# Moving the digit decoding and the norm finishing one phase later on the Vector engine, with matching reordering on the Scalar and Pool engines

A Trainium2 kernel in raw Bass, reviewed for correctness before it was run.

## The reference

~~~python
import numpy as np
import jax
import jax.numpy as jnp
def _softmax(x, axis=-1):
    return jax.nn.softmax(x, axis=axis)
def _gelu(x):
    return jax.nn.gelu(x, approximate=True)
def _silu(x):
    return jax.nn.silu(x)
def _sigmoid(x):
    return jax.nn.sigmoid(x)
def _layernorm(x, axis=-1, eps=1e-05):
    m = jnp.mean(x, axis=axis, keepdims=True)
    v = jnp.var(x, axis=axis, keepdims=True)
    return (x - m) / jnp.sqrt(v + eps)
def _scatter_add(tgt, idx, src, axis=0):
    return tgt.at[idx].add(src)
def _segment_sum(src, seg, n):
    return jax.ops.segment_sum(src, seg, n)
kernel_name = 'mk_audio_tower_d1_tok_aud1d512_r4_067c72'
def setup_inputs(seed: int=0):
    np.random.seed(seed)
    _w = jnp.asarray
    def _rec_inputs():
        import jax
        import jax.numpy as jnp
        _rk = jax.random.key(seed)
        x = 0.000214012 + 1.00007 * jax.random.normal(jax.random.fold_in(_rk, 1), (32, 40000), jnp.float32)
        return x
    x = _rec_inputs()
    def _L0_tok_setup():
        import jax, jax.numpy as jnp
        import numpy as np
        HOP = 128
        def _dct_ortho_basis(n):
            k = np.arange(n)[:, None].astype(np.float64)
            t = np.arange(n)[None, :].astype(np.float64)
            D = np.cos(np.pi * (2.0 * t + 1.0) * k / (2.0 * n))
            scale = np.full((n, 1), np.sqrt(2.0 / n))
            scale[0, 0] = np.sqrt(1.0 / n)
            return jnp.asarray((scale * D).astype(np.float32))
        key = jax.random.key(seed)
        x = jax.random.normal(key, (32, 262000), dtype=jnp.float32)
        return {'x': x}
    _L0_tok_all = _L0_tok_setup()
    _L0_tok_in = {k: v for k, v in _L0_tok_all.items() if k in ()}
    del _L0_tok_all
    def _L0_attn_setup():
        import jax, jax.numpy as jnp
        import numpy as np
        key = jax.random.key(seed)
        x = jax.random.normal(key, (8, 1024, 128), dtype=jnp.float32)
        return {'x': x}
    _L0_attn_all = _L0_attn_setup()
    _L0_attn_in = {k: v for k, v in _L0_attn_all.items() if k in ()}
    del _L0_attn_all
    def _L0_ffn_setup():
        import jax, jax.numpy as jnp
        import numpy as np
        B, S, D, O = (1, 512, 128, 128)
        H, QD, K, PK = (8, 64, 16, 64)
        N = PK * PK
        HALF = QD // 2
        def _l2norm(x):
            n = jnp.sqrt(jnp.sum(x * x, axis=-1, keepdims=True))
            return x / jnp.maximum(n, 1e-12)
        key = jax.random.key(seed)
        ks = jax.random.split(key, 9)
        return {'hidden_states': jax.random.normal(ks[0], (B, S, D), jnp.float32), 'Wq': jax.random.normal(ks[1], (H * QD, D), jnp.float32) * 0.02, 'bq': jnp.zeros((H * QD,), jnp.float32), 'ln_g': jnp.ones((QD,), jnp.float32), 'ln_b': jnp.zeros((QD,), jnp.float32), 'keys0': jax.random.normal(ks[2], (PK, HALF), jnp.float32) * 0.02, 'keys1': jax.random.normal(ks[3], (PK, HALF), jnp.float32) * 0.02, 'expert_down': jax.random.normal(ks[4], (N, D), jnp.float32) * 0.02, 'expert_up': jax.random.normal(ks[5], (N, O), jnp.float32) * 0.02}
    _L0_ffn_all = _L0_ffn_setup()
    _L0_ffn_in = {k: v for k, v in _L0_ffn_all.items() if k in ('Wq', 'bq', 'ln_g', 'ln_b', 'keys0', 'keys1', 'expert_down', 'expert_up')}
    del _L0_ffn_all
    return {'x': x, 'L0_ffn_Wq': _L0_ffn_in['Wq'], 'L0_ffn_bq': _L0_ffn_in['bq'], 'L0_ffn_ln_g': _L0_ffn_in['ln_g'], 'L0_ffn_ln_b': _L0_ffn_in['ln_b'], 'L0_ffn_keys0': _L0_ffn_in['keys0'], 'L0_ffn_keys1': _L0_ffn_in['keys1'], 'L0_ffn_expert_down': _L0_ffn_in['expert_down'], 'L0_ffn_expert_up': _L0_ffn_in['expert_up']}
def reference(x, L0_ffn_Wq, L0_ffn_bq, L0_ffn_ln_g, L0_ffn_ln_b, L0_ffn_keys0, L0_ffn_keys1, L0_ffn_expert_down, L0_ffn_expert_up):
    import jax
    import jax.numpy as jnp
    def _L0_tok_ref(x):
        import jax, jax.numpy as jnp
        import numpy as np
        HOP = 128
        def _dct_ortho_basis(n):
            k = np.arange(n)[:, None].astype(np.float64)
            t = np.arange(n)[None, :].astype(np.float64)
            D = np.cos(np.pi * (2.0 * t + 1.0) * k / (2.0 * n))
            scale = np.full((n, 1), np.sqrt(2.0 / n))
            scale[0, 0] = np.sqrt(1.0 / n)
            return jnp.asarray((scale * D).astype(np.float32))
        x_len = x.shape[-1]
        pad_len = HOP - x_len % HOP
        x = jnp.pad(x, [(0, 0)] * (x.ndim - 1) + [(0, pad_len)])
        n_frames = x.shape[-1] // HOP
        frames = x.reshape(x.shape[:-1] + (n_frames, HOP))
        D = _dct_ortho_basis(HOP)
        return jnp.einsum('bfh,kh->bfk', frames, D)
    def _L0_attn_ref(x):
        import jax, jax.numpy as jnp
        import numpy as np
        scores = jnp.einsum('bnd,bmd->bnm', x, x)
        attn = jax.nn.softmax(scores, axis=2)
        return jnp.einsum('bnm,bmd->bnd', attn, x)
    def _L0_ffn_ref(hidden_states, Wq, bq, ln_g, ln_b, keys0, keys1, expert_down, expert_up):
        import jax, jax.numpy as jnp
        import numpy as np
        B, S, D, O = (1, 512, 128, 128)
        H, QD, K, PK = (8, 64, 16, 64)
        N = PK * PK
        HALF = QD // 2
        def _l2norm(x):
            n = jnp.sqrt(jnp.sum(x * x, axis=-1, keepdims=True))
            return x / jnp.maximum(n, 1e-12)
        b, s, d = hidden_states.shape
        q = (hidden_states @ Wq.T + bq).reshape(b, s, H, QD)
        mu = jnp.mean(q, axis=-1, keepdims=True)
        var = jnp.mean((q - mu) ** 2, axis=-1, keepdims=True)
        q = (q - mu) / jnp.sqrt(var + 1e-05) * ln_g + ln_b
        q0, q1 = (q[..., :HALF], q[..., HALF:])
        s0 = jnp.einsum('bshq,eq->bshe', _l2norm(q0), _l2norm(keys0))
        s1 = jnp.einsum('bshq,eq->bshe', _l2norm(q1), _l2norm(keys1))
        sc0, ix0 = jax.lax.top_k(s0, K)
        sc1, ix1 = jax.lax.top_k(s1, K)
        cs = (sc0[..., :, None] + sc1[..., None, :]).reshape(b, s, H, K * K)
        ci = (ix0[..., :, None] + ix1[..., None, :]).reshape(b, s, H, K * K)
        fs, pos = jax.lax.top_k(cs, K)
        fi = jnp.take_along_axis(ci, pos, axis=-1)
        w = jax.nn.softmax(fs, axis=-1)
        down = expert_down[fi]
        up = expert_up[fi]
        inner = jnp.einsum('bsd,bshkd->bshk', hidden_states, down)
        act = jax.nn.gelu(inner, approximate=False)
        out = jnp.einsum('bshk,bshko->bso', act * w, up)
        return out
    h = _L0_tok_ref(x)
    h = h + _L0_attn_ref(_layernorm(h, axis=-1))
    h = h + _L0_ffn_ref(_layernorm(h, axis=-1), L0_ffn_Wq, L0_ffn_bq, L0_ffn_ln_g, L0_ffn_ln_b, L0_ffn_keys0, L0_ffn_keys1, L0_ffn_expert_down, L0_ffn_expert_up)
    return h
_drawn_inputs = setup_inputs
def setup_inputs(seed=0):
    import zlib
    import numpy as np
    out = dict(_drawn_inputs(seed))
    spreads = {'L0_ffn_bq': (0.0, 0.8), 'L0_ffn_ln_g': (1.0, 0.6), 'L0_ffn_ln_b': (0.0, 0.8)}
    factors = {'L0_ffn_Wq': 8.0,
     'L0_ffn_keys0': 8.0,
     'L0_ffn_keys1': 8.0,
     'L0_ffn_expert_down': 8.0,
     'L0_ffn_expert_up': 8.0}
    for name, (base, spread) in spreads.items():
        noise = np.random.default_rng([zlib.crc32(name.encode()), seed]).standard_normal(out[name].shape)
        drawn = base * np.exp(spread * noise) if base else spread * noise
        out[name] = jnp.asarray(drawn.astype(out[name].dtype))
    for name, factor in factors.items():
        out[name] = (out[name] * factor).astype(out[name].dtype)
    return out
~~~

## The kernel before

This version passed the check below.

Parts that the change does not touch are left out, as marked.

~~~python
from contextlib import ExitStack
import numpy as np
import concourse.bass as bass
from concourse import mybir
F32 = mybir.dt.float32
BF16 = mybir.dt.bfloat16
I32 = mybir.dt.int32
U32 = mybir.dt.uint32
ALU = mybir.AluOpType
ACT = mybir.ActivationFunctionType
AX = mybir.AxisListType
D = 128
B, LEN = 32, 40000
NF = LEN // D + 1
TAIL = LEN - (NF - 1) * D
PAIRS = B // 2
PT = 2 * NF
NT = 5
START = [0, 128, 256, 384, PT - 128]
NTILES = PAIRS * NT
CH = [(0, 128), (128, 128), (256, NF - 256)]
H, QD, HALF, KEYS, TOP = 8, 64, 32, 64, 16
CAND = [(0, 1, 16, 0), (1, 1, 8, 16), (2, 2, 5, 24), (4, 4, 3, 34), (8, 8, 1, 46)]
NC = 54
NC8 = 38
FOLD = [(slice(34, 38), 0, 12), (slice(38, 42), 0, 8), (slice(42, 46), 0, 4), (slice(50, 54), 0, 4),
        (slice(46, 50), 1, 4), (slice(32, 34), 1, 12)]
NX, NY = 32, 4
NS = 4
NG, NQ = 4, 32
PICKED = -1000.0
SHIFT = 64.0
BASE = 768.0
RSQRT_MAGIC = float(0x5F3759DF)
RING = [0, 1, 0, 1, 2]
F_USES = [
# ... lines 37 to 39 left out
READ = {"VAR": ("stat_full", 1, 1), "ST0": ("stdT_full", 2, 1), "ST1": ("stdT_full", 2, 2)}
# ... lines 41 to 58 left out
def build(nc, x, Wq, bq, ln_g, ln_b, keys0, keys1, down, up, ident_d, dct_d, indc_d, sel_d, row8_d, sel3_d, out):
    h2_dram = nc.dram_tensor("h2_scratch", [B * NF, D], F32).ap()
    out_rows = out.rearrange("b f d -> (b f) d")
    ctx = ExitStack()
    with ctx:
        def sb(name, shape, dt=F32):
            return ctx.enter_context(nc.sbuf_tensor(name, shape, dt))
        def pb(name, shape):
            return ctx.enter_context(nc.psum_tensor(name, shape, F32))
        def sem(name):
            return ctx.enter_context(nc.semaphore(name))
# ... lines 70 to 80 left out
        WK = sb("WK", [128, 1024])
        bKs = sb("bKs", [81, 1024], BF16)
        WB = sb("WB", [128, 16])
# ... lines 84 to 96 left out
        KB = sb("KB", [128, 256])
        DT = sb("DT", [128, 128])
# ... lines 99 to 104 left out
        E = sb("E", [128, 2, 3, NF])
# ... lines 106 to 160 left out
        WD = sb("WD", [128, 3, 3 * NY, NQ])
        ws = sb("ws", [128, NY, NQ])
        GL = sb("GL", [128, NY, NT, NQ])
        G = sb("G", [128, NY, NQ])
# ... lines 165 to 191 left out
        SC = pb("SC", [128, 1024])
        U = pb("U", [128, 512])
        EB = pb("EB", [128, 512])
        STE = EB[:, 0:256]
        QB = [pb(f"QB{i}", [128, 512]) for i in range(2)]
        FO = QB[1][:, 384:512]
        FB = [pb(f"FB{i}", [128, 512]) for i in range(2)]
# ... lines 199 to 250 left out
        def _(sp):
# ... lines 252 to 261 left out
            loads += [(upR[32 * g:32 * g + 32, :, :], up[0:128, :].rearrange("(x y) d -> x y d", y=NY))
                      for g in range(NG)]
            for dst, src in loads:
                sp.dma_start(dst, src).then_inc(s["loaded"], 16)
# ... lines 266 to 279 left out
            def front(j, t, p):
                if (t, p) == (2, 0):
                    if not isinstance(j, int) or j + 1 < PAIRS:
                        load_x(j + 1)
                if (t, p) in ((2, 1), (2, 2)):
# ... lines 285 to 291 left out
            def slot(k, t, p):
                if p != 3:
                    return
                if exists(k, t, 5):
# ... lines 296 to 299 left out
                    sp.dma_start(out_rows[bass.ds(row + lead, 128 - lead), :],
                                 ofin[lead:128, RING[t], :]).then_inc(out_stored[RING[t]], 16)
                if exists(k, t, 3):
                    n, tt = NT * k + t - 3, (t - 3) % NT
                    kk = k if t >= 3 else k - 1
                    after(sp, s["fin_full"], n - 1)
                    for b in range(2):
                        sp.wait_ge(h2_stored[b], 32 * kk + 32)
                    sp.dma_start(res[:, RING[tt], :], h2_dram[bass.ds(PT * kk + START[tt], 128), :]
                                 ).then_inc(res_full[RING[tt]], 16)
            load_x(0)
            drive(sp, slot, front, lambda t, p: None)
            for i, uses in enumerate((2 * PAIRS, 2 * PAIRS, PAIRS)):
                sp.wait_ge(out_stored[i], 16 * uses + 16)
        @block.tensor
        def _(pe):
# ... lines 316 to 399 left out
            def inner(k):
                pe.wait_ge(s["sraw_full"], NT * k + NT)
                for y in range(NY):
                    at = 160 * y if y < 3 else 512
                    for g in range(NG):
                        w = DT[:, y:128:NY]
                        last = mm(SC[32 * g:32 * g + 32, at:at + 160], w, hidT[:, :, NQ * g:NQ * g + NQ], start=True, stop=True)
                last.then_inc(s["inner_full"], 1)
            def scores(k1, t1):
# ... lines 409 to 429 left out
            def slot(k, t, p):
# ... lines 431 to 436 left out
                if p == 1 and exists(k, t, 3):
                    pe.wait_ge(s["w1_full"], n - 2)
                    less(RING[(t - 3) % NT], 0).then_inc(s["rest1_full"], 1)
                if p == 2 and exists(k, t, 3):
                    pe.wait_ge(s["w2_full"], n - 2)
                    less(RING[(t - 3) % NT], 1).then_inc(s["rest2_full"], 1)
                if p == 3 and exists(k, t, 5):
                    after(pe, s["wd_full"], 4 * (n - 4) + 2 if exists(k, t, 4) else 4 * NTILES)
                    pe.wait_ge(s["gd_full"], n - 4)
                    pe.wait_ge(res_full[RING[t]], 16 * ring_use(k - 1, t) + 16)
                    for y in range(NY):
                        mm(FO, Gd[:, y, :], upR[:, y, :], start=(y == 0), stop=False)
                    mm(FO, ident[:], res[:, RING[t], :], start=False, stop=True).then_inc(s["fo_full"], 1)
                if exists(k, t, 4):
                    buf = RING[(t - 4) % NT]
                    if p == 0:
                        pe.wait_ge(s["alpha_full"], n - 3)
                        pe.wait_ge(s["bw_full"], n - 3)
                    bank = QB[p % 2]
                    after(pe, s["wd_full"], 4 * (n - 4) + p - 1)
                    bwv = bw[:, buf, :, :].rearrange("p s (a g q) -> p s a g q", a=2, g=NG)
                    for u in range(8):
                        for a in range(2):
                            last = mm(bank[:, 48 * u:48 * u + 48], alpha[:, buf, a, :, 8 * p + u],
                                      bwv[:, :, a, :, 8 * p + u], start=(a == 0), stop=(a == 1))
                    last.then_inc(s["quads_full"], 1)
                if p == 3 and exists(k, t, 2):
                    after(pe, s["lo_full"], n - 2)
                    pe.wait_ge(s["y_full"], n - 1)
                    rows(Ye, identb, STE, True).then_inc(s["eb_full"], 1)
                    after(pe, s["w3_full"], n - 2)
                    rows(Yw, ident, U[:, 0:256], False).then_inc(s["st_full"], 1)
# ... lines 469 to 497 left out
        def _(act):
            A = nc.scalar.activation
# ... lines 500 to 516 left out
            def front(j, t, p):
# ... lines 518 to 541 left out
                if (t, p) in ((0, 3), (1, 0)):
                    b = t
                    after(act, s["gl_full"], j - 1)
                    for c, (st, n) in enumerate(CH):
                        name = f"S{b}{c}"
                        bank = f_wait(act, name, j)
                        A(E[0:n, b, c, :], bank[0:n, 0:NF], ACT.Exp, bias=cneg64[0:n, :]).then_inc(s["e_full"], 1)
                if (t, p) == (2, 0):
                    for b in range(2):
                        act.wait_ge(s["h2c_full"], 2 * j + b + 1)
                        squares(ss[1], lambda c, n: h2c[0:n, b, c, :], hid, b, s["ss2_full"])
                    for b in range(2):
                        after(act, h2_stored[b], 32 * j)
                        for c, (st, n) in enumerate(CH):
                            last = A(h2n[0:n, b, c, :], h2c[0:n, b, c, :], ACT.Identity, bias=hcs[0:n, b, c, D:D + 1])
                        last.then_inc(s["h2_full"], 1)
                if (t, p) == (2, 1):
# ... lines 559 to 561 left out
                            last = A(hid[0:n, b, c, :], h2c[0:n, b, c, :], ACT.Copy,
                                     scale=sy[1][0:n, 3 * b + c:3 * b + c + 1])
                        last.then_inc(s["hid_full"], 1)
                if (t, p) == (2, 2):
                    for b in range(2):
                        bank = f_wait(act, f"hT{b}", j)
                        A(hidTn[:, NF * b:NF * b + NF], bank[:, 0:NF], ACT.Copy).then_inc(s["hidTn_full"], 1)
                if (t, p) in ((2, 2), (3, 0)):
                    b = t - 2
                    for c in range(4):
                        bank = f_wait(act, f"P{b}{c}", j)
                        A(sq[:, c, NF * b:NF * b + NF], bank[:, 0:NF], ACT.Square, bias=bqc[:, c:c + 1]
                          ).then_inc(s["sq_full"], 1)
                if (t, p) == (4, 0):
                    act.wait_ge(s["hidTn_full"], 2 * j + 2)
                    A(hidT[:, 0:4, :].rearrange("p t c -> p (t c)"), hidTn[:, 0:512], ACT.Copy)
                    A(hidT[:, 4, :], hidTn[:, START[4]:PT], ACT.Copy).then_inc(s["hidT_full"], 1)
                if (t, p) == (4, 0):
                    bank = f_wait(act, "ST0", j)
                    A(stdT[:, 0:4, :], bank[0:81, :].rearrange("p (t c) -> p t c", t=4), ACT.Copy).then_inc(s["stdT_full"], 1)
                    bank = f_wait(act, "ST1", j)
                    A(stdT[:, 4, :], bank[0:81, 0:128], ACT.Copy).then_inc(s["stdT_full"], 1)
            def slot(k, t, p):
                n = NT * k + t
                if p == 0 and exists(k, t, 3):
                    act.wait_ge(s["eb_full"], n - 2)
                    after(act, s["alpha_full"], n - 3)
                    for c in range(NS):
                        last = A(hi[:, c, :], STE, ACT.Identity, bias=cdig[:, c:c + 1])
                    last.then_inc(s["his_full"], 1)
                if p == 0 and exists(k, t, 2):
                    buf = RING[(t - 2) % NT]
                    act.wait_ge(s["c2_full"], n - 1)
                    after(act, s["zs_full"], n - 2)
                    A(zexp[:], top[:], ACT.Exp).then_inc(s["zexp_full"], 1)
                    after(act, s["y_full"], n - 2)
                    A(m[:], c2[:], ACT.Relu, scale=-1.0, bias=cpick[:]).then_inc(s["m_full"], 1)
                    after(act, s["wz_full"], n - 2)
                    A(wexp[:], cs[:, buf, :, :], ACT.Exp).then_inc(s["wexp_full"], 1)
                if p == 0 and exists(k, t, 3):
                    buf = RING[(t - 3) % NT]
                    act.wait_ge(s["st_full"], n - 2)
                    after(act, s["bw_full"], n - 4)
                    A(wp[:, buf, 0, :], U[:, 0:256], ACT.Copy).then_inc(s["w1_full"], 1)
                if p == 1 and exists(k, t, 5):
                    act.wait_ge(s["g_full"], n - 4)
                    for g in range(NG):
                        r = slice(32 * g, 32 * g + 32)
                        last = A(Gd[r, :, 32 * g:32 * g + 32], G[r, :, :], ACT.Copy)
                    last.then_inc(s["gd_full"], 1)
                if p == 0 and exists(k, t, 1):
                    buf = RING[(t - 1) % NT]
                    act.wait_ge(s["halves_full"], n)
                    after(act, s["ci_full"], n - 1)
                    A(idxf[:], idx[:, buf, :, :], ACT.Identity, bias=cquart[:]).then_inc(s["idxf_full"], 1)
                if p == 0 and t == NT - 1 and exists(k, 0, 0):
                    act.wait_ge(s["inner_full"], k + 1)
                    A(GLn[:, 0:480], SC[:, 0:480], ACT.Gelu)
                    A(GLn[:, 480:640], SC[:, 512:672], ACT.Gelu).then_inc(s["gelu_full"], 1)
                if p == 3 and t == NT - 1 and exists(k, 0, 0):
                    act.wait_ge(s["gelu_full"], k + 1)
                    after(act, s["g_full"], NT * k)
                    A(GL[:].rearrange("p y t q -> p (y t q)"), GLn, ACT.Copy).then_inc(s["gl_full"], 1)
                if p == 1 and exists(k, t, -1):
                    buf = RING[(t + 1) % NT]
                    act.wait_ge(s["scores_full"], n + 2)
                    after(act, s["halves_full"], n)
                    A(sraw[:, buf, :], SC[:], ACT.Copy).then_inc(s["sraw_full"], 1)
                if p == 1 and exists(k, t, 3):
                    act.wait_ge(s["rest1_full"], n - 2)
                    A(wp[:, RING[(t - 3) % NT], 1, :], U[:, 0:256], ACT.Copy).then_inc(s["w2_full"], 1)
                if p == 2 and exists(k, t, 3):
                    act.wait_ge(s["rest2_full"], n - 2)
                    A(wp[:, RING[(t - 3) % NT], 2, :], U[:, 0:256], ACT.Copy).then_inc(s["w3_full"], 1)
                if exists(k, t, 4):
                    act.wait_ge(s["quads_full"], 4 * (n - 4) + p + 1)
                if p == 3 and exists(k, t, 5):
                    buf = RING[t]
                    act.wait_ge(s["fo_full"], n - 4)
                    act.wait_ge(out_stored[buf], 16 * ring_use(k - 1, t) + 16)
                    A(ofin[:, buf, :], FO, ACT.Copy).then_inc(s["fin_full"], 1)
                if exists(k, t, 4):
                    if p == 0:
                        after(act, s["ws_steps"], 2 * (n - 5))
                    blocks = QB[p % 2][:, 0:384].rearrange("p (u s g) -> p s u g", u=8, g=NG)
                    for g in range(NG):
                        r = slice(32 * g, 32 * g + 32)
                        last = A(WD[r, RING[(t - 4) % NT], :, 8 * p:8 * p + 8], blocks[r, :, :, g], ACT.Copy)
                    last.then_inc(s["wd_full"], 1)
            def late(t, p):
# ... lines 652 to 664 left out
        def _(pool):
            tt = nc.gpsimd.tensor_tensor
            def newton(y, xh, a, c, sem_, base, end=None):
                i = 0
                for r in range(3):
                    for o, p0, p1, op in ((a, y, y, ALU.mult), (a, a, xh, ALU.mult), (a, a, c, ALU.add), (end if end is not None and r == 2 else y, y, a, ALU.mult)):
                        if i:
                            pool.wait_ge(sem_, base + i)
                        tt(o, p0, p1, op).then_inc(sem_, 1)
                        i += 1
            def setup():
# ... lines 676 to 685 left out
                nc.gpsimd.memset(cpick[:], PICKED + 1.0)
                for c in range(NS):
                    nc.gpsimd.memset(cdig[:, c:c + 1], BASE - float(NY * NX // NS * c))
                nc.gpsimd.memset(cquart[:], -0.75).then_inc(s["zeroed"], 1)
                pool.wait_ge(s["zeroed"], 2)
# ... lines 691 to 693 left out
            def front(j, t, p):
# ... lines 695 to 700 left out
                if (t, p) == (3, 3):
# ... lines 702 to 713 left out
                    tt(sdr[:].rearrange(by_tile, t=NT), std[:].rearrange(by_tile, t=NT), parts(0)[:, :, 0, :],
                       ALU.subtract).then_inc(s["std_steps"], 1)
                    pool.wait_ge(s["std_steps"], 5 * j + 3)
                    tt(parts(1), thrice(sdr[:]), thrice(one[:]), ALU.mult).then_inc(s["std_steps"], 1)
                    pool.wait_ge(s["std_steps"], 5 * j + 4)
                    tt(sdr[:].rearrange(by_tile, t=NT), sdr[:].rearrange(by_tile, t=NT), parts(1)[:, :, 0, :],
                       ALU.subtract).then_inc(s["std_steps"], 1)
                    pool.wait_ge(s["std_steps"], 5 * j + 5)
                    tt(parts(2), thrice(sdr[:]), thrice(one[:]), ALU.mult).then_inc(s["std_full"], 1)
# ... lines 723 to 729 left out
                    pool.wait_ge(s["nrm_steps"], 4 * j + 2)
                    tt(nw[:], nA[:], nC[:], ALU.add).then_inc(s["nrm_steps"], 1)
                    pool.wait_ge(s["nrm_steps"], 4 * j + 3)
                    tt(n2[:], nw[:], nB[:], ALU.add).then_inc(s["nrm_steps"], 1)
            def cells(dst, v, done):
                halves = v.rearrange("p (h a) r -> p h a r", a=2)
                for i0, ni, nj, off in CAND:
# ... lines 737 to 739 left out
                    a1 = halves[:, :, 1, 0:nj].unsqueeze(2).to_broadcast([128, H, ni, nj])
                    last = tt(o, a0, a1, ALU.add)
                last.then_inc(done, 1)
            def slot(k, t, p):
                n = NT * k + t
                if p == 0 and exists(k, t, 5):
                    pool.wait_ge(s["wd_full"], 4 * (n - 4))
                    wd = WD[:, RING[t], :, :]
                    tt(ws[:], wd[:, 0:NY, :], wd[:, NY:2 * NY, :], ALU.add).then_inc(s["ws_steps"], 1)
                    pool.wait_ge(s["ws_steps"], 2 * (n - 5) + 1)
                    tt(ws[:], ws[:], wd[:, 2 * NY:3 * NY, :], ALU.add).then_inc(s["ws_steps"], 1)
                    pool.wait_ge(s["ws_steps"], 2 * (n - 5) + 2)
                    pool.wait_ge(s["gl_full"], k)
                    tt(G[:], ws[:], GL[:, :, t, :], ALU.mult).then_inc(s["g_full"], 1)
                if p == 0 and exists(k, t, 1):
                    buf = RING[(t - 1) % NT]
                    pool.wait_ge(s["halves_full"], n)
                    kk, t1 = (k, t - 1) if t else (k - 1, NT - 1)
                    pool.wait_ge(s["rn_steps"], 12 * kk + 12)
                    after(pool, s["cs_full"], n - 1)
                    tt(vs[:], vals[:, buf, :, :], rn[:, 16 * t1:16 * t1 + 16].unsqueeze(2).to_broadcast([128, 16, TOP]), ALU.mult
                       ).then_inc(s["vs_full"], 1)
                    pool.wait_ge(s["vs_full"], n)
                    after(pool, s["wexp_full"], n - 2)
                    cells(cs[:, buf, :, :], vs[:], s["cs_full"])
                if p == 0 and t == 0 and exists(k, t, 0):
                    pool.wait_ge(s["seed4_full"], k + 1)
                    newton(y4[:], xh4[:], na[:], c15[:], s["rn_steps"], 12 * k, rn[:])
                if p == 1 and exists(k, t, 1):
                    buf = RING[(t - 1) % NT]
                    if exists(k, t, 3):
                        pool.wait_ge(s["beta_full"], n - 2)
                    pool.wait_ge(s["idxf_full"], n)
                    cells(ci[:, buf, :, :], idxf[:], s["ci_full"])
                if p == 2 and exists(k, t, 2):
                    buf = RING[(t - 2) % NT]
                    pool.wait_ge(s["rz_full"], n - 1)
                    pool.wait_ge(s["wexp_full"], n - 1)
                    tt(wz[:], wexp[:], rz[:].unsqueeze(2).to_broadcast([128, H, NC]), ALU.mult).then_inc(s["wz_full"], 1)
                    pool.wait_ge(s["wz_full"], n - 1)
                    pool.wait_ge(s["m_full"], n - 1)
                    after(pool, s["st_full"], n - 2)
                    for Y, src in ((Yw, wz[:]), (Ye, ci[:, buf, :, :])):
                        last = tt(Y[:].rearrange("p c h -> p h c"), src, m[:], ALU.mult)
                    last.then_inc(s["y_full"], 1)
                if p == 3 and exists(k, t, 3):
                    buf = RING[(t - 3) % NT]
                    pool.wait_ge(s["w3_full"], n - 2)
                    pool.wait_ge(s["beta_full"], n - 2)
                    after(pool, s["quads_full"], 4 * (n - 4))
                    for i in range(3):
                        last = tt(bw[:, buf, NY * i:NY * i + NY, :], beta[:, buf, :, :],
                                  wp[:, buf, i, :].unsqueeze(1).to_broadcast([128, NY, 256]), ALU.mult)
                    last.then_inc(s["bw_full"], 1)
            setup()
            drive(pool, slot, front, lambda t, p: None)
        @block.vector
        def _(dve):
            V = nc.vector
            def seed(x_, xh, y, done):
                V.tensor_scalar(xh, x_, -0.5, None, ALU.mult)
                V.tensor_scalar(y.bitcast(I32), x_.bitcast(I32), -0.5, RSQRT_MAGIC, ALU.mult, ALU.add).then_inc(done, 1)
            def heads(ap, n=QD):
                return ap.rearrange("p (h q) -> p h q", q=n)
            def setup():
# ... lines 805 to 807 left out
                dve.wait_ge(s["kss_part"], 1)
                V.tensor_reduce(kss[:], ksq[:], AX.X, ALU.add).then_inc(s["kss_part"], 1)
                dve.wait_ge(s["kss_part"], 2)
                V.tensor_scalar(kss[:], kss[:], 1e-24, None, ALU.max).then_inc(s["kss_part"], 1)
                dve.wait_ge(s["kss_part"], 3)
                seed(kss[:], kxh[:], ky[:], s["kseed_full"])
                V.tensor_reduce(bmean[:], heads(bqB[:]), AX.X, ALU.add).then_inc(s["bmean_full"], 1)
                dve.wait_ge(s["bmean_full"], 1)
                V.tensor_scalar(bmean[:], bmean[:], 1.0 / QD, None, ALU.mult).then_inc(s["bmean_full"], 1)
                dve.wait_ge(s["bmean_full"], 2)
                V.tensor_tensor(heads(bqB[:]), heads(bqB[:]), bmean[:].unsqueeze(2).to_broadcast([128, H, QD]),
                                ALU.subtract).then_inc(s["bqc_in_full"], 1)
                dve.wait_ge(s["bqc_in_full"], 1)
                V.tensor_tensor(heads(gbq[:]), heads(bqB[:]), gB[:].unsqueeze(1).to_broadcast([128, H, QD]),
# ... lines 822 to 826 left out
                dve.wait_ge(s["bm_half"], 1)
                V.tensor_tensor(Bm[:], Bm[:], bm1[:], ALU.add).then_inc(s["weights_ready"], 1)
                dve.wait_ge(s["wqT_full"], 1)
                V.tensor_reduce(wmean[:], heads(U[:]), AX.X, ALU.add).then_inc(s["wmean_full"], 1)
                dve.wait_ge(s["wmean_full"], 1)
                V.tensor_scalar(wmean[:], wmean[:], 1.0 / QD, None, ALU.mult).then_inc(s["wmean_full"], 1)
                dve.wait_ge(s["wmean_full"], 2)
                V.tensor_tensor(heads(WcT[:]), heads(U[:]), wmean[:].unsqueeze(2).to_broadcast([128, H, QD]),
                                ALU.subtract).then_inc(s["wcT_full"], 1)
                dve.wait_ge(s["wcT_full"], 1)
                V.tensor_tensor(heads(WgT[:]), heads(WcT[:]), gB[:].unsqueeze(1).to_broadcast([128, H, QD]),
                                ALU.mult).then_inc(s["weights_ready"], 1)
                dve.wait_ge(s["knewton"], 12)
                for i in range(4):
                    V.tensor_scalar(kp[:, i, 32 * i:32 * i + 32], kin[:, i % 2, :], ky[:, i % 2:i % 2 + 1], None,
                                    ALU.mult).then_inc(s["kn_full"], 1)
            def row_seed(i, j, done):
                dve.wait_ge((s["ss1_full"], s["ss2_full"])[i], 2 * j + 2)
                V.tensor_scalar(sv[i][:], ss[i][:], 1.0 / D, 1e-5, ALU.mult, ALU.add).then_inc((s["sv1"], s["sv2"])[i], 1)
                dve.wait_ge((s["sv1"], s["sv2"])[i], j + 1)
                seed(sv[i][:], sxh[i][:], sy[i][:], done)
            def front(j, t, p):
                if (t, p) == (0, 1):
                    row_seed(0, j, s["seed1_full"])
                if (t, p) == (1, 3):
                    for b in range(2):
# ... lines 853 to 858 left out
                        for c, (st, n) in enumerate(CH):
                            last = V.scalar_tensor_tensor(out=h2c[0:n, b, c, :], in0=bank[0:n, 129 * c:129 * c + D],
                                                          scalar=rden[0:n, 3 * b + c:3 * b + c + 1], in1=hcs[0:n, b, c, 0:D],
                                                          op0=ALU.mult, op1=ALU.add)
                        last.then_inc(s["h2c_full"], 1)
                if (t, p) == (2, 1):
                    row_seed(1, j, s["seed2_full"])
                if (t, p) == (3, 3):
                    bank = f_wait(dve, "VAR", j)
                    stat = bank[:, 0:40 * NT].rearrange("p (t n) -> p t n", t=NT)
                    V.tensor_scalar(v3[:].rearrange("p (t h) -> p t h", t=NT), stat[:, :, 0:H], 1e-5, None, ALU.add
                                    ).then_inc(s["v3_full"], 1)
                    V.tensor_copy(nA[:].rearrange("p (t n) -> p t n", t=NT), stat[:, :, 8:24])
                    V.tensor_tensor(nB[:].rearrange("p (t n) -> p t n", t=NT), stat[:, :, 24:40],
                                    Bc2[:].unsqueeze(1).to_broadcast([128, NT, 16]), ALU.add).then_inc(s["stat_full"], 1)
                    dve.wait_ge(s["v3_full"], j + 1)
                    seed(v3[:], xh3[:], y3[:], s["seed3_full"])
            def norms(j):
                dve.wait_ge(s["nrm_steps"], 4 * j + 4)
                after(dve, s["rn_steps"], 12 * j)
                V.scalar_tensor_tensor(out=n2[:], in0=nw[:], scalar=1e-7, in1=n2[:], op0=ALU.mult, op1=ALU.max
                                       ).then_inc(s["n2_steps"], 1)
                dve.wait_ge(s["n2_steps"], 2 * j + 1)
                V.scalar_tensor_tensor(out=n2[:].rearrange("p (n a) -> p n a", a=2),
                                       in0=v3[:].unsqueeze(2).to_broadcast([128, 40, 2]), scalar=1e-24,
                                       in1=n2[:].rearrange("p (n a) -> p n a", a=2), op0=ALU.mult, op1=ALU.max
                                       ).then_inc(s["n2_steps"], 1)
                dve.wait_ge(s["n2_steps"], 2 * j + 2)
                seed(n2[:], xh4[:], y4[:], s["seed4_full"])
            def slot(k, t, p):
                n = NT * k + t
                if p == 0 and exists(k, t, 0):
                    dve.wait_ge(s["sraw_full"], n + 1)
                    after(dve, s["cs_full"], n - 1)
                    after(dve, s["idxf_full"], n - 1)
                    V.tensor_copy(mark[:, t:t + 1], ident[:, 0:1])
                if exists(k, t, 0) and p in (1, 2):
                    buf = RING[t]
                    chain = s["top_chain"]
                    raw = [sraw[:, buf, KEYS * i:KEYS * i + KEYS] for i in range(16)]
                    rest = [hrest[:, KEYS * i:KEYS * i + KEYS] for i in range(16)]
                    if p == 1:
                        for i in range(16):
                            V.max(vals[:, buf, i, 0:8], raw[i]).then_inc(chain, 1)
                        for i in range(16):
                            dve.wait_ge(chain, i + 1)
                            V.match_replace(rest[i], vals[:, buf, i, 0:8], raw[i], -1e30).then_inc(chain, 1)
                    else:
                        for i in range(16):
                            dve.wait_ge(chain, 16 + i + 1)
                            V.max(vals[:, buf, i, 8:16], rest[i]).then_inc(chain, 1)
                        for i in range(16):
                            V.max_index(idx[:, buf, i, 0:8], vals[:, buf, i, 0:8], raw[i]).then_inc(chain, 1)
                        for i in range(16):
                            dve.wait_ge(chain, 32 + i + 1)
                            last = V.max_index(idx[:, buf, i, 8:16], vals[:, buf, i, 8:16], rest[i])
                            last.then_inc(chain if i < 15 else s["halves_full"], 1)
                if p == 1:
                    digits, sums = exists(k, t, 3), exists(k, t, 2)
                    old = RING[(t - 3) % NT]
                    if digits:
                        dve.wait_ge(s["his_full"], n - 2)
                        V.scalar_tensor_tensor(out=lo[:], in0=STE, scalar=BASE, in1=hi[:, 0, :], op0=ALU.add, op1=ALU.subtract
                                               ).then_inc(s["lo_full"], 1)
                        after(dve, s["quads_full"], 4 * (n - 4))
                        h8 = hi[:].rearrange("p c (m q) -> p c m q", q=NQ)
                        a8 = alpha[:, old, :, :, :].rearrange("p a (g c x) q -> p c (a g) x q", g=NG, c=NS)
                        for xx in range(NX // NS):
                            last = V.tensor_scalar(a8[:, :, :, xx, :], h8, BASE + float(NY * xx), None, ALU.is_equal)
                        last.then_inc(s["alpha_full"], 1)
                    if digits:
                        after(dve, s["bw_full"], n - 4)
                        dve.wait_ge(s["lo_full"], n - 2)
                        for y in range(NY):
                            last = V.tensor_scalar(beta[:, old, y, :], lo[:], y - 1.5, None, ALU.is_equal)
                        last.then_inc(s["beta_full"], 1)
                    if t == NT - 1 and exists(k, t, -1):
                        norms(k + 1)
                    if sums:
                        dve.wait_ge(s["cand_chain"], 31)
                        dve.sem_clear(s["cand_chain"])
                        dve.wait_ge(s["zexp_full"], n - 1)
                        V.tensor_reduce(zs[:], zexp[:], AX.X, ALU.add).then_inc(s["zs_full"], 1)
                    if sums:
                        dve.wait_ge(s["zs_full"], n - 1)
                        after(dve, s["wz_full"], n - 2)
                        V.reciprocal(rz[:], zs[:]).then_inc(s["rz_full"], 1)
                if p == 3:
                    if exists(k, t, 1):
                        buf = RING[(t - 1) % NT]
                        dve.wait_ge(s["cs_full"], n)
                        after(dve, s["wexp_full"], n - 1)
                        V.tensor_copy(mark[:, NT + t:NT + t + 1], ident[:, 0:1])
                        chain = s["cand_chain"]
                        for h in range(H):
                            V.max(top[:, h, 0:8], cs[:, buf, h, 0:NC8]).then_inc(chain, 1)
                        for h in range(H):
                            dve.wait_ge(chain, h + 1)
                            V.match_replace(crest[:, h, :], top[:, h, 0:8], cs[:, buf, h, :], PICKED).then_inc(chain, 1)
                        for h in range(H):
                            dve.wait_ge(chain, H + h + 1)
                            V.max(top[:, h, 8:16], crest[:, h, :]).then_inc(chain, 1)
# ... lines 961 to 967 left out
            def late(t, p):
                if (t, p) == (0, 2):
# ... lines 970 to 972 left out
                    dve.wait_ge(step, 1)
                    V.tensor_reduce(WB[:], heads(tmpb[:], HALF), AX.X, ALU.add).then_inc(step, 1)
                    dve.wait_ge(step, 2)
                    V.tensor_scalar(WB[:], WB[:], 2.0, None, ALU.mult).then_inc(step, 1)
                    V.tensor_tensor(heads(tmpb[:]), heads(gbq[:]), bB[:].unsqueeze(1).to_broadcast([128, H, QD]), ALU.mult
                                    ).then_inc(step, 1)
                    dve.wait_ge(step, 4)
                    V.tensor_reduce(Bc2[:], heads(tmpb[:], HALF), AX.X, ALU.add).then_inc(step, 1)
                    dve.wait_ge(step, 5)
                    V.tensor_scalar(Bc2[:], Bc2[:], 2.0, None, ALU.mult)
                    V.tensor_tensor(bsq[:], bB[:], bB[:], ALU.mult).then_inc(step, 1)
                    dve.wait_ge(step, 6)
                    V.tensor_reduce(C2[:], heads(bsq[:], HALF), AX.X, ALU.add).then_inc(step, 1)
                    V.tensor_tensor(gsq[:], gcol[:], gcol[:], ALU.mult).then_inc(step, 1)
                    dve.wait_ge(step, 8)
                    V.tensor_scalar(indc[:, :, 8:24], indc[:, :, 8:24], gsq[:], None, ALU.mult).then_inc(step, 1)
                if (t, p) == (1, 0):
                    step = s["bk_steps"]
                    dve.wait_ge(s["wk_psum"], 1)
                    for half in range(2):
# ... lines 993 to 995 left out
                        dve.wait_ge(step, 4 * half + 1)
                        V.tensor_tensor(bkr[:, cols], src, bk[:, 0, cols], ALU.subtract).then_inc(step, 1)
                        dve.wait_ge(step, 4 * half + 2)
                        V.tensor_copy(bk[:, 1, cols], bkr[:, cols]).then_inc(step, 1)
                        dve.wait_ge(step, 4 * half + 3)
                        V.tensor_tensor(bk[:, 2, cols], bkr[:, cols], bk[:, 1, cols], ALU.subtract).then_inc(step, 1)
            setup()
            drive(dve, slot, front, late)
def constants():
    kk = np.arange(D)[:, None].astype(np.float64)
    tt = np.arange(D)[None, :].astype(np.float64)
    basis = np.cos(np.pi * (2.0 * tt + 1.0) * kk / (2.0 * D))
    scale = np.full((D, 1), np.sqrt(2.0 / D))
# ... lines 1009 to 1028 left out
_INS = ["x", "L0_ffn_Wq", "L0_ffn_bq", "L0_ffn_ln_g", "L0_ffn_ln_b", "L0_ffn_keys0", "L0_ffn_keys1",
        "L0_ffn_expert_down", "L0_ffn_expert_up"]
def kernel(**inputs):
# ... lines 1032 to 1035 left out
    for name, a in [(n, inputs[n]) for n in _INS] + list(constants().items()):
        a = np.ascontiguousarray(a)
        arrays[f"in_{name}"] = a
        args.append(nc.dram_tensor(f"in_{name}", a.shape, mybir.dt.from_np(a.dtype), kind="ExternalInput").ap())
    out = nc.dram_tensor("out_0", (B, NF, D), F32, kind="ExternalOutput").ap()
# ... lines 1041 to 1044 left out
~~~

## The change

The change rebalances the four phases of a tile slot. The Vector engine's digit work (`lo`, `alpha`, `beta`) moves from phase 1 into phase 2, between the two `max_index` sweeps, and `norms` follows it. The Scalar engine therefore produces `zexp`, `m`, `wexp`, the first `wp` part and `idxf` before the `hi` digits. The Pool engine no longer holds its `ci` cells back until `beta` is done, so index work can start earlier.

~~~diff
--- before.py
+++ after.py
@@ -582,14 +582,8 @@
                     bank = f_wait(act, "ST1", j)
                     A(stdT[:, 4, :], bank[0:81, 0:128], ACT.Copy).then_inc(s["stdT_full"], 1)
             def slot(k, t, p):
                 n = NT * k + t
-                if p == 0 and exists(k, t, 3):
-                    act.wait_ge(s["eb_full"], n - 2)
-                    after(act, s["alpha_full"], n - 3)
-                    for c in range(NS):
-                        last = A(hi[:, c, :], STE, ACT.Identity, bias=cdig[:, c:c + 1])
-                    last.then_inc(s["his_full"], 1)
                 if p == 0 and exists(k, t, 2):
                     buf = RING[(t - 2) % NT]
                     act.wait_ge(s["c2_full"], n - 1)
                     after(act, s["zs_full"], n - 2)
@@ -613,8 +607,14 @@
                     buf = RING[(t - 1) % NT]
                     act.wait_ge(s["halves_full"], n)
                     after(act, s["ci_full"], n - 1)
                     A(idxf[:], idx[:, buf, :, :], ACT.Identity, bias=cquart[:]).then_inc(s["idxf_full"], 1)
+                if p == 0 and exists(k, t, 3):
+                    act.wait_ge(s["eb_full"], n - 2)
+                    after(act, s["alpha_full"], n - 3)
+                    for c in range(NS):
+                        last = A(hi[:, c, :], STE, ACT.Identity, bias=cdig[:, c:c + 1])
+                    last.then_inc(s["his_full"], 1)
                 if p == 0 and t == NT - 1 and exists(k, 0, 0):
                     act.wait_ge(s["inner_full"], k + 1)
                     A(GLn[:, 0:480], SC[:, 0:480], ACT.Gelu)
                     A(GLn[:, 480:640], SC[:, 512:672], ACT.Gelu).then_inc(s["gelu_full"], 1)
@@ -766,10 +766,8 @@
                     pool.wait_ge(s["seed4_full"], k + 1)
                     newton(y4[:], xh4[:], na[:], c15[:], s["rn_steps"], 12 * k, rn[:])
                 if p == 1 and exists(k, t, 1):
                     buf = RING[(t - 1) % NT]
-                    if exists(k, t, 3):
-                        pool.wait_ge(s["beta_full"], n - 2)
                     pool.wait_ge(s["idxf_full"], n)
                     cells(ci[:, buf, :, :], idxf[:], s["ci_full"])
                 if p == 2 and exists(k, t, 2):
                     buf = RING[(t - 2) % NT]
@@ -884,8 +882,26 @@
                                        in1=n2[:].rearrange("p (n a) -> p n a", a=2), op0=ALU.mult, op1=ALU.max
                                        ).then_inc(s["n2_steps"], 1)
                 dve.wait_ge(s["n2_steps"], 2 * j + 2)
                 seed(n2[:], xh4[:], y4[:], s["seed4_full"])
+            def digits(k, t):
+                n = NT * k + t
+                if exists(k, t, 3):
+                    old = RING[(t - 3) % NT]
+                    dve.wait_ge(s["his_full"], n - 2)
+                    V.scalar_tensor_tensor(out=lo[:], in0=STE, scalar=BASE, in1=hi[:, 0, :], op0=ALU.add, op1=ALU.subtract
+                                           ).then_inc(s["lo_full"], 1)
+                    after(dve, s["quads_full"], 4 * (n - 4))
+                    h8 = hi[:].rearrange("p c (m q) -> p c m q", q=NQ)
+                    a8 = alpha[:, old, :, :, :].rearrange("p a (g c x) q -> p c (a g) x q", g=NG, c=NS)
+                    for xx in range(NX // NS):
+                        last = V.tensor_scalar(a8[:, :, :, xx, :], h8, BASE + float(NY * xx), None, ALU.is_equal)
+                    last.then_inc(s["alpha_full"], 1)
+                    after(dve, s["bw_full"], n - 4)
+                    dve.wait_ge(s["lo_full"], n - 2)
+                    for y in range(NY):
+                        last = V.tensor_scalar(beta[:, old, y, :], lo[:], y - 1.5, None, ALU.is_equal)
+                    last.then_inc(s["beta_full"], 1)
             def slot(k, t, p):
                 n = NT * k + t
                 if p == 0 and exists(k, t, 0):
                     dve.wait_ge(s["sraw_full"], n + 1)
@@ -908,33 +924,19 @@
                             dve.wait_ge(chain, 16 + i + 1)
                             V.max(vals[:, buf, i, 8:16], rest[i]).then_inc(chain, 1)
                         for i in range(16):
                             V.max_index(idx[:, buf, i, 0:8], vals[:, buf, i, 0:8], raw[i]).then_inc(chain, 1)
+                        digits(k, t)
                         for i in range(16):
                             dve.wait_ge(chain, 32 + i + 1)
                             last = V.max_index(idx[:, buf, i, 8:16], vals[:, buf, i, 8:16], rest[i])
                             last.then_inc(chain if i < 15 else s["halves_full"], 1)
+                if p == 2 and not exists(k, t, 0):
+                    digits(k, t)
+                if p == 2 and t == NT - 1 and exists(k, t, -1):
+                    norms(k + 1)
                 if p == 1:
-                    digits, sums = exists(k, t, 3), exists(k, t, 2)
-                    old = RING[(t - 3) % NT]
-                    if digits:
-                        dve.wait_ge(s["his_full"], n - 2)
-                        V.scalar_tensor_tensor(out=lo[:], in0=STE, scalar=BASE, in1=hi[:, 0, :], op0=ALU.add, op1=ALU.subtract
-                                               ).then_inc(s["lo_full"], 1)
-                        after(dve, s["quads_full"], 4 * (n - 4))
-                        h8 = hi[:].rearrange("p c (m q) -> p c m q", q=NQ)
-                        a8 = alpha[:, old, :, :, :].rearrange("p a (g c x) q -> p c (a g) x q", g=NG, c=NS)
-                        for xx in range(NX // NS):
-                            last = V.tensor_scalar(a8[:, :, :, xx, :], h8, BASE + float(NY * xx), None, ALU.is_equal)
-                        last.then_inc(s["alpha_full"], 1)
-                    if digits:
-                        after(dve, s["bw_full"], n - 4)
-                        dve.wait_ge(s["lo_full"], n - 2)
-                        for y in range(NY):
-                            last = V.tensor_scalar(beta[:, old, y, :], lo[:], y - 1.5, None, ALU.is_equal)
-                        last.then_inc(s["beta_full"], 1)
-                    if t == NT - 1 and exists(k, t, -1):
-                        norms(k + 1)
+                    sums = exists(k, t, 2)
                     if sums:
                         dve.wait_ge(s["cand_chain"], 31)
                         dve.sem_clear(s["cand_chain"])
                         dve.wait_ge(s["zexp_full"], n - 1)
~~~

## The check

The check is the build for the chip, then a run in the instruction-level simulator with its race detector on. The run must end, and the outputs must be finite and agree with the reference within bounds. The ways it can end:

A. it passes
B. a data race: two accesses to the same memory (SBUF, PSUM or DRAM) that nothing orders, a PSUM bank conflict among them
C. a semaphore race: a wait that different increments can meet, or an increment or clear that is not ordered with a wait and can change what the wait sees
D. deadlock or hang: instructions wait on each other for ever, whether the build finds the cycle, the simulator stops, or the run times out
E. NaN or inf turns up in an output or on the way
F. wrong values: finite, but they differ from the reference by more than the check allows
G. a read of memory that was never written or still holds another tile's data, or an access out of bounds
H. the build refuses the kernel: no space, an operand or instruction that the hardware rules do not allow, or a check of the builder such as low-precision accumulation
I. the chip stops the program with an error

## The review, before the run

**Deadlock.** In slot n, DVE phase 2 waits `his_full >= n-2`, which ACT posts in phase 0 of slot n. Everything ACT waits for before `hi` is posted by slot n-1 at the latest, including:
- `c2_full n-1`, `halves_full n` and `alpha_full n-3` from DVE
- `y_full n-2` and `ci_full n-1` from Pool
- `st_full n-2` and `eb_full n-2` from PE

PE needs `lo_full n-2` only in phase 3, Pool needs `beta_full n-2` only in phase 3, and PE needs `alpha_full` in the next slot. `norms(k+1)` still precedes the `seed4_full` wait at the next t = 0. No cycle.

**Digit buffers.**
- `hi`: ACT still waits `alpha_full n-3`. The `lo` read precedes `alpha` in DVE order. Safe.
- `STE`: ACT reads, then DVE reads after `his_full`, then PE rewrites after `lo_full n-2`. No bank overlap.
- `alpha`: RING reuse is at least two tiles apart, and `quads_full 4*(n-4)` covers tile n-5.
- `beta`: `bw_full n-4` covers tile n-5.
- `beta` reading `lo`: covered by the `lo_full` wait.

**Removed Pool wait.** `ci` is written and read only by Pool. Its rewrite must follow the `Ye` read of tile n-3. ACT waits `y_full n-2` before `m`, and `idxf` comes later on ACT, so `idxf_full n` carries that order. The multiply into `bw` keeps its own `beta_full` wait.

**Semaphores.** `top_chain` reaches 48 before the first `max_index` sweep and 64 with it, before `digits`. The later waits need 33 to 48. `cand_chain` is still cleared after 31. Increment counts are unchanged. When tile n does not exist, `not exists(k, t, 0)` still calls `digits`, once per slot.

**Names and values.** `slot` no longer assigns `digits`, so the call reaches the new function. `old` is local there. The arithmetic is unchanged.

**Least trusted place: the rewrite of `lo` in the drain of the pipeline.** `lo` has one buffer. The four `beta` instructions read it, and the next slot's `scalar_tensor_tensor(out=lo[:] ...)` overwrites it. The writer waits only for `his_full`, not for `beta_full`.

In steady state, the candidate chain waits in phase 3 come after `beta` on DVE. A wait on a later DVE increment proves `beta` complete.

In the old tail, `sums` followed `digits` in phase 1. `dve.wait_ge(s["zs_full"], n - 1)` then proved it.

In the new tail, let N = NTILES:
- Slot N+1: `sums` runs in phase 1, then `digits` for tile N-2 in phase 2. Phase 3 has no candidates, because tile N does not exist.
- Slot N+2: `sums` is false, so the next DVE instruction is the `lo` write for tile N-1.

The only wait between is `his_full >= N`. It rests on:
- `eb_full N`, which needs `lo_full N-1` and `y_full N`
- `alpha_full N-1`
- ACT's earlier `st_full N` and `bw_full N-2`

None implies `beta_full N-1`. Pool waits for that count in phase 3 of slot N+1, after its `y_full`. The removed Pool wait would not have helped, since `exists(k, t, 1)` is false there.

So a write after a read on one engine has no semaphore order. The Vector queue is strict FIFO, so the chip would very likely give right values. The open question is whether the detector asks for a completed wait between two overlapping DVE instructions. The kernel suggests its author expects that: `after(pool, s["cs_full"], n - 1)` guards Pool's own rewrite of `vs`, and the `mark` copies use separate columns. If FIFO order satisfies the detector, nothing else found here would fail.

Chances: A 0.41, B 0.48, C 0.03, D 0.04, E 0.005, F 0.015, G 0.005, H 0.01, I 0.005.

Forecast: B

## The result

The version failed with a data race.

~~~text
RaceCondition: Single-core race (core 0)
WRITE(lo) without proper synchronization with prior op READ(lo) which is DVE instruction #10745, but this WRITE is only synchronized with DVE instructions through #10741.
Prior Instruction I-41002 : DVE TensorScalarPtr out=[dt.bfloat16@beta_set+1792:[[3072, 128], [1, 256]]] in=[dt.bfloat16@lo_set:[[256, 128], [1, 256]], 1.5] op0=AluOpType.is_equal reverse0=False op1=AluOpType.bypass reverse1=False apply_transpose=False is_tensor_scalar_addr=False is_scalar_tensor_tensor=False is_tensor_tensor_scan=False negate_second_output=False  update:S[beta_full]++1
Current Instruction I-41004 : DVE TensorScalarPtr wait:S[his_full]>=80 out=[dt.bfloat16@lo_set:[[256, 128], [1, 256]]] in=[dt.float32@EB_set:[[512, 128], [1, 256]], 768, dt.bfloat16@hi_set:[[1024, 128], [1, 256]]] op0=AluOpType.add reverse0=False op1=AluOpType.subtract reverse1=False apply_transpose=False is_tensor_scalar_addr=False is_scalar_tensor_tensor=True is_tensor_tensor_scan=False negate_second_output=False  update:S[lo_full]++1
~~~

## The repair

A later version passed the same check. Against the failing version:

~~~diff
--- before.py
+++ after.py
@@ -882,18 +882,19 @@
                                        in1=n2[:].rearrange("p (n a) -> p n a", a=2), op0=ALU.mult, op1=ALU.max
                                        ).then_inc(s["n2_steps"], 1)
                 dve.wait_ge(s["n2_steps"], 2 * j + 2)
                 seed(n2[:], xh4[:], y4[:], s["seed4_full"])
             def digits(k, t):
                 n = NT * k + t
                 if exists(k, t, 3):
                     old = RING[(t - 3) % NT]
                     dve.wait_ge(s["his_full"], n - 2)
+                    after(dve, s["beta_full"], n - 3)
                     V.scalar_tensor_tensor(out=lo[:], in0=STE, scalar=BASE, in1=hi[:, 0, :], op0=ALU.add, op1=ALU.subtract
                                            ).then_inc(s["lo_full"], 1)
                     after(dve, s["quads_full"], 4 * (n - 4))
                     h8 = hi[:].rearrange("p c (m q) -> p c m q", q=NQ)
                     a8 = alpha[:, old, :, :, :].rearrange("p a (g c x) q -> p c (a g) x q", g=NG, c=NS)
                     for xx in range(NX // NS):
                         last = V.tensor_scalar(a8[:, :, :, xx, :], h8, BASE + float(NY * xx), None, ALU.is_equal)
                     last.then_inc(s["alpha_full"], 1)
                     after(dve, s["bw_full"], n - 4)
~~~

## Why

**The fault.** `lo` is a single buffer. The four `beta` instructions in `digits` read it, and the next call's `V.scalar_tensor_tensor(out=lo[:], in0=STE, ...)` overwrites it. Before that write the failing version waits only on `his_full`, and on one trip that wait says nothing about the last `beta` read.

**Which trip.** Take `exists(k, t, d)` to mean that tile n - d exists, as its uses suggest. There are PAIRS * NT = 16 * 5 = 80 tiles, numbered 0 to 79.
- The failing write carries `wait:S[his_full]>=80`. The code waits `his_full >= n - 2`, so n = 82 and the tile is n - 3 = 79, the last one.
- The prior read writes `beta_set+1792`. With 1024 elements per buffer and 256 per `y`, that is buffer 1, y = 3, which agrees with the scalar 1.5 and with the `beta_full` increment.
- Tile 78, handled in slot 81, has `RING[3]` = 1. The read is therefore the last `beta` of slot 81.

**Why nothing ordered them.** In slots 1 to 80, phase 3 runs the candidate chain on DVE. Its waits, such as `dve.wait_ge(chain, h + 1)`, are met by DVE instructions issued after `beta`, so passing them proves that `beta` is complete.

In slot 81, phase 3 has no candidates because tile 80 does not exist. `sums` still runs, but in phase 1, before `digits` in phase 2. In slot 82 `sums` is false. No DVE wait on a later DVE increment lies between the read and the write.

The cross-engine path does not help. ACT posts the 80th `his_full` after `eb_full` 80 and `alpha_full` 79. `alpha_full` 79 is tile 78's `alpha`, issued just before its four `beta` instructions. This fits the message: synchronised through #10741, with the prior read at #10745, four later. Pool does wait for `beta_full` 79, but in phase 3 of slot 81, after the `y_full` that PE uses, so ACT does not inherit that wait.

**Why the earlier version passed.** `digits` and `sums` both ran in phase 1, with `digits` first. In slot 81, `dve.wait_ge(s["zs_full"], n - 1)` waited for a DVE reduction issued after `beta`. The move to phase 2 removed that incidental ordering.

**The repair.** The one added line is `after(dve, s["beta_full"], n - 3)`, placed before the `lo` write. At n = 82 it waits for 79, the increment carried by the last `beta` read of tile 78. The awaited instruction stands earlier in the same queue, so the wait cannot form a cycle. This is a real completion order between the read and the overwrite and does more than quiet the check. It also states the dependency on every trip, where before it followed from whatever ran in between.

**What had no part in it.** The removed Pool wait on `beta_full` stays removed in the repaired version, which passed. In slots 81 and 82 it would not have run, since `exists(k, t, 1)` is false there. The ACT reordering and the moved `norms` also stayed.

**Not settled.** The bodies of `after`, `exists` and `drive` are among the lines left out, so the trip count rests on how they are used. Reading #10741 as the last `alpha` also rests on the instruction spacing.

## On a chip

Harm on a chip is unlikely but not excluded by anything shown. The Trainium skill's VectorE page describes a pipe drain after each op but adds that a next op that is not held starts earlier, so the drain alone settles nothing. The later write here also waits for a `his_full` that ACT posts after tile 78's `alpha` is complete. The same page measures stale results only for an unsynchronised read after a write on that engine; it reports nothing for this case of a write after a read.

## The review in hindsight

The review was right and named the exact buffer, pair of instructions and slots. The deciding step was to leave the steady state and trace the drain, asking which DVE wait still followed `beta` when phase 3 had no candidates and `sums` now came first. Its statement "None implies `beta_full N-1`" is what the message reports, with N = 80.

The one open point was whether the detector accepts queue order between two DVE instructions. The run answers no. The review's 0.41 for a pass mostly reflected that doubt. Its hint from `after(pool, s["cs_full"], n - 1)`, a wait on the same engine's own progress before it rewrites `vs`, pointed the right way. The remark about the `mark` columns added little, but it did not affect the result.

## What to carry to other kernels

When work moves to another phase of a software pipeline, list the waits that used to follow it on the same engine, because an unrelated one may have been ordering a single-buffered tile's reuse. Repeat the list for the fill and drain trips, where optional stages and their waits are absent. This race detector wants a completed semaphore wait or an explicit drain between a read and a later overwrite even when both are Vector instructions; here a wait on the last reader's own increment supplied it.
